# A change to a kernel

A Trainium2 kernel in raw Bass. Each change is traced through the code before it is run; then its result is given, and at the end why.

## The inputs

From the reference program:

~~~python
kernel_name = 'mk_hybrid_d1_jaxref_r4_9c7f5c'
~~~

The reference program's inputs, by name, type and shape:

~~~text
L0_attn_a_x: float32 [2, 1024, 512]
L0_attn_a_Wq: float32 [512, 512]
L0_attn_a_bq: float32 [512]
L0_attn_a_Wk: float32 [512, 512]
L0_attn_a_bk: float32 [512]
L0_attn_a_Wv: float32 [512, 512]
L0_attn_a_bv: float32 [512]
L0_attn_a_Wbeta: float32 [512, 4]
L0_attn_a_bbeta: float32 [4]
L0_attn_a_Walpha: float32 [512, 4]
L0_attn_a_balpha: float32 [4]
L0_attn_b_W_q: float32 [512, 512]
L0_attn_b_W_k: float32 [512, 512]
L0_attn_b_W_v: float32 [512, 512]
L0_attn_b_W_o: float32 [512, 512]
L0_ffn_wq_gate: int32 [1408, 512]
L0_ffn_s_gate: float32 [1408]
L0_ffn_wq_up: int32 [1408, 512]
L0_ffn_s_up: float32 [1408]
L0_ffn_wq_down: int32 [512, 1408]
L0_ffn_s_down: float32 [512]
~~~

## The kernel

This version passes the check below. Parts that the changes do not touch are left out, as marked.

~~~python
from contextlib import ExitStack
import concourse.bass as bass
from concourse import mybir
F32 = mybir.dt.float32
F32R = mybir.dt.float32r
BF16 = mybir.dt.bfloat16
F16 = mybir.dt.float16
I32 = mybir.dt.int32
ALU = mybir.AluOpType
ACT = mybir.ActivationFunctionType
AX = mybir.AxisListType
P = 128
# ... lines 13 to 22 left out
BT = 2 * GT
BTOK = BT * P
ZERO_POINT = 128.0
LN_EPS = 1e-5
# ... lines 27 to 39 left out
LO = 2.0 ** 11
# ... lines 41 to 46 left out
STAGES = [("start", 0, {2: 1, 3: 1, 4: 1, 5: 1}),
          ("A", 0, {0: 13, 1: 13, 2: 8, 3: 12, 4: 8, 5: 15, 6: 7, 7: 8}),
          ("A", 1, {0: 13, 1: 13, 2: 12, 3: 12, 4: 8, 5: 15, 6: 7, 7: 8}),
# ... lines 50 to 56 left out
def turn(phase, bank, b, i):
    total = 0
    for name, batch, uses in STAGES:
        if (name, batch) == (phase, b):
            return total + i + 1
# ... lines 62 to 70 stand in the diff
                        wqT, wkT, wvT, wo, gateT, s_gate, upT, s_up, downT, s_down, out):
    base = (nc.sbuf_base + 63) // 64 * 64
    def at(name, offset, cols, dtype=F32):
        return nc.alloc_sbuf_tensor_at(name, [P, cols], dtype, offset=base + offset)
# ... lines 75 to 88 left out
    xmv = at("xmv", W2 + 61184, 16)
    xvar = at("xvar", W2 + 61248, 8)
    xrstd = at("xrstd", W2 + 61280, 8)
    wd_scale = at("wd_scale", W2 + 61312, JT)
    wd_bias = at("wd_bias", W2 + 61376, JT)
    xn = at("xn", CONST + 2560, 2 * D)
# ... lines 95 to 98 left out
    ln_bn = at("ln_bn", CONST + 6784, 4 * 6)
    ln_mv = at("ln_mv", CONST + 6912, 4 * 2)
    ln_var = at("ln_var", CONST + 6944, 4)
    ln_rstd = at("ln_rstd", CONST + 6976, 4)
    minus_half = at("minus_half", CONST + 7008, 4)
# ... lines 104 to 238 left out
    ln_mv_done = sem("ln_mv_done")
    ln_var_done = sem("ln_var_done")
    ln_rstd_done = sem("ln_rstd_done")
    ln_xn_done = sem("ln_xn_done")
# ... lines 243 to 281 left out
    x_updated = sem("x_updated")
# ... lines 283 to 306 left out
    PREP = {"start": lambda l: (2 + l, 0), "A": lambda l: (2, l),
            "FB": lambda l: ((0, 24), (1, 20), (3, 12), (4, 10))[l],
# ... lines 309 to 311 left out
    def prep_stage(phase):
        return "F1" if phase == "FB" else phase
    def prep_batch(phase, b):
        return 1 if phase == "FB" else b
    def prep_x(phase, b, l):
        if phase in ("start", "FB"):
            tile = l
        elif l < 4:
            tile = b * BT + 4 + l
        else:
            tile = (1 - b) * BT + l - 4
        return xres[:, tile * D:(tile + 1) * D]
    def prep_col(phase, l):
        return l * P if phase in ("start", "FB") else ((l + 4) % 8) * P
    def xt_tile(t, col):
        return t[:, :].rearrange("p (k n) -> p k n", k=KT)[:, :, col:col + P]
    def prep_dest(phase, b, l, to_a, to_b):
        if phase in ("start", "A"):
            return to_a
        return to_b[0 if phase == "FB" or (b == 0 and l < 4) else 1]
# ... lines 332 to 335 left out
    def hi_read(phase, b, l):
        t = hi_tile(phase, b, l)
        return t.bitcast(F32) if phase in ("start", "A") else t
    def prepares(phase, b, l):
# ... lines 340 to 345 stand in the diff
        if blk == 0:
            return "A", 1, (2, 4 + 2 * i), (2, 5 + 2 * i)
        if blk == 2:
            return "B", 1, (0, 8 + i), (1, 8 + i)
        phase = "F1" if blk == 1 else "F2"
# ... lines 351 to 402 left out
    def updates(blk, t):
        return 8 * blk + t + 1
    def pT(i):
        return (aT_hi[:, 0:BTOK], aT_lo[:, 0:BTOK]) if i == BT - 1 else (pT_hi[:, :], pT_lo[:, :])
    def steps_of(engine, dst, src, s, c):
        return engine.tensor_tensor(dst[:, :].rearrange("p (h d) -> p h d", h=HEADS),
                                    src[:, 16 * s + 4 * c:16 * s + 4 * c + 4].bitcast(F32).unsqueeze(2)
                                    .broadcast_to([P, HEADS, P]),
                                    tri_r[:, :].bitcast(F32).unsqueeze(1).broadcast_to([P, HEADS, P]), ALU.mult)
# ... lines 412 to 425 left out
        def read_out(self, use):
            self.eng.wait_ge(drained[use[0]], self.value(use) + 1)
    block = nc.Block()
    def cols(t, i, n=D):
        return t[:, i * n:(i + 1) * n]
    with block as blk:
        @blk.sync
        def _(sp):
# ... lines 434 to 459 left out
            use = Use(sp, "A", 1)
# ... lines 461 to 475 left out
            for b in range(BATCHES):
                for t in range(BT):
                    sp.wait_ge(x_updated, updates(2 + b, t))
                    n = b * BT + t
                    sp.dma_start(out[n * P:(n + 1) * P, :], xres[:, n * D:(n + 1) * D]).then_inc(x_out, 16)
# ... lines 481 to 490 stand in the diff
                    nc.gpsimd.tensor_tensor(xrstd[:, l:l + 1], xvar[:, l:l + 1], minus_half[:, 0:1],
                                            ALU.pow).then_inc(ln_rstd_done, 1)
            def x_sums(blk, i):
                n, v = 4 * blk + i, min(blk, 1)
                pool.wait_ge(x_t2_done, n + 1)
                if n > 0:
                    pool.wait_ge(x_34_lo, n)
                nc.gpsimd.tensor_tensor(x_last[v][:, 0:2 * P], x_mid[v][:, 2 * P:4 * P], x_first[v][:, 0:2 * P],
                                        ALU.subtract).then_inc(x_t34_done, 1)
                nc.gpsimd.tensor_tensor(x_last[v][:, 2 * P:4 * P], x_first[v][:, 2 * P:4 * P],
                                        x_mid[v][:, 2 * P:4 * P], ALU.subtract).then_inc(x_t34_done, 1)
            def x_ab_low(blk, i):
                n, v = 4 * blk + i, min(blk, 1)
                pool.wait_ge(x_ab_hi, n + 1)
                nc.gpsimd.tensor_tensor(xf_cols(AB_LO, i), four(x_first[v][:, :]), xf_cols(AB_HI, i),
                                        ALU.subtract).then_inc(x_ab_lo, 1)
            def x_12_low(blk, i):
                n, v = 4 * blk + i, min(blk, 1)
                pool.wait_ge(x_12_hi, n + 1)
                nc.gpsimd.tensor_tensor(xf_cols(T12_LO, i), four(x_mid[v][:, :]), xf_cols(T12_HI, i),
                                        ALU.subtract).then_inc(x_12_lo, 1)
            nc.gpsimd.memset(wab_raw[:, :], 0.0).then_inc(wab_zero, 1)
            nc.gpsimd.memset(minus_half[:, :], -0.5).then_inc(consts_set, 1)
# ... lines 514 to 529 left out
            nc.gpsimd.tensor_scalar(after_r[:, :], tri[:, :], -1.0, 1.0, ALU.mult, ALU.add).then_inc(consts_done, 1)
            for l in (0, 2):
                pool.wait_ge(ln_var_done, l + 2)
                nc.gpsimd.tensor_tensor(ln_rstd[:, l:l + 2], ln_var[:, l:l + 2], minus_half[:, 0:2],
                                        ALU.pow).then_inc(ln_rstd_done, 2)
            pool.wait_ge(wa_hi, 1)
            low, raw = (w[:, :].rearrange("p (k n) -> p k n", k=KT)[:, :, AB:2 * AB] for w in (wab, wab_raw))
            nc.gpsimd.tensor_tensor(low, raw, low.bitcast(F32), ALU.subtract).then_inc(wab_lo_done, 1)
            for w0, ks, hi0, done in ((KT, range(KT - 1), 2, wk_lo_done), (0, range(2, KT), 2 * KT, wq_lo_done)):
                for k in ks:
                    pool.wait_ge(wa_hi, hi0 + k)
                    nc.gpsimd.tensor_tensor(cols(wqk_lo, w0 + k), cols(wqk_raw, w0 + k),
                                            cols(wqk_hi, w0 + k).bitcast(F32), ALU.subtract).then_inc(done, 1)
            for b in range(BATCHES):
                def scale_k(s, c):
# ... lines 545 to 550 left out
                    nc.gpsimd.tensor_tensor(kscale[:, r:r + 4], kscale[:, r:r + 4], minus_half[:, :],
                                            ALU.pow).then_inc(kscale_step, 1)
# ... lines 553 to 555 left out
                    nc.gpsimd.tensor_tensor(kscale[:, r:r + 4], kscale[:, r:r + 4],
                                            beta[:, 16 * s + 4 * c:16 * s + 4 * c + 4],
                                            ALU.mult).then_inc(kscale_step, 1)
                    pool.wait_ge(kscale_step, n * 3 + 3)
                    kv = cols(kn, c % 2).rearrange("p (h d) -> p h d", h=HEADS)
                    nc.gpsimd.tensor_tensor(kv, kv, kscale[:, r:r + 4].unsqueeze(2).broadcast_to([P, HEADS, P]),
                                            ALU.mult).then_inc(k_scaled, 1)
# ... lines 563 to 566 left out
                def mask_decay(s, c):
                    u = Use(pool, "A", b)
# ... lines 569 to 573 left out
                def weight_k(s, c):
# ... lines 575 to 577 left out
                    nc.gpsimd.tensor_tensor(kw[:, :].rearrange("p (h d) -> p h d", h=HEADS), kv,
                                            dv.broadcast_to([P, HEADS, P]), ALU.mult).then_inc(kw_ready, 1)
                for s in range(2):
                    if s == 0:
                        scale_k(0, 0)
                        log_steps(0, 0)
                    for c in range(4):
# ... lines 585 to 591 stand in the diff
                        if c < 3:
                            scale_k(s, c + 1)
                            log_steps(s, c + 1)
                        elif s == 0:
                            scale_k(1, 0)
                            log_steps(1, 0)
                        if b == 1 and (s, c) in X_STEPS:
                            x_sums(0, X_STEPS.index((s, c)))
                            x_ab_low(0, X_STEPS.index((s, c)))
                            x_12_low(0, X_STEPS.index((s, c)))
                        if b == 1 and (s, c) in X_STATS:
                            x_rstd(0, X_STATS.index((s, c)))
                        if b == 1 and (s, c) in ((1, 1), (1, 2)):
                            for k in (0, 1) if c == 1 else (2, 3):
                                pool.wait_ge(wqT_hi_done, k + 1)
                                nc.gpsimd.tensor_tensor(cols(qk_lo, k), cols(qk_raw, k), cols(qk_hi, k).bitcast(F32),
                                                        ALU.subtract).then_inc(wq_split, 1)
            def ffn(phase, b):
                blk = BLOCK[phase, b]
                u = Use(pool, phase, b)
                def hid_second(j):
# ... lines 613 to 617 left out
                    nc.gpsimd.tensor_tensor(hid2[:, :], up2[:, :], gate2[:, :], ALU.mult).then_inc(hid2_done, 1)
                def rest(hid, hi_done, rest_done, j, half):
                    pool.wait_ge(hi_done, JT * blk + j + 1)
                    nc.gpsimd.tensor_tensor(hid[:, :], hid[:, :], hid_part(hid_hi, j, half),
                                            ALU.subtract).then_inc(rest_done, 1)
                for j in range(JT + 2):
# ... lines 624 to 628 left out
                    if blk == 0 and j == 0:
                        Use(pool, "mid", 0).read_out((3, 1))
                        nc.gpsimd.tensor_tensor(v_scale[:, :], v_mean[:, :], minus_half[:, 0:1],
                                                ALU.pow).then_inc(v_scale_done, 1)
                    if blk == 0 and 2 <= j < 5:
                        for d in {2: (1, 3), 3: (5, 7), 4: (9,)}[j]:
                            pool.wait_ge(wd_scaled, 2)
# ... lines 636 to 648 stand in the diff
                    nc.gpsimd.tensor_tensor(cols(yt, t % 2), cols(yt, t % 2), sd_rows[:, :],
                                            ALU.mult).then_inc(y_scaled, 1)
                    if b == 0 and t in X_AFTER:
                        i = X_AFTER.index(t)
                        x_sums(blk + 1, i)
                        x_ab_low(blk + 1, i)
                        x_12_low(blk + 1, i)
            for k in range(KT):
                pool.wait_ge(vo_hi_done, 2 * k + 1)
                nc.gpsimd.tensor_tensor(cols(wvT_lo, k), cols(wvT_raw, k), cols(wvT_hi, k).bitcast(F32),
                                        ALU.subtract).then_inc(vo_split, 1)
                pool.wait_ge(vo_hi_done, 2 * k + 2)
                nc.gpsimd.tensor_tensor(wo_lo[k][:, :], wo_raw[k][:, :], wo_hi[k][:, :].bitcast(F32),
                                        ALU.subtract).then_inc(vo_split, 1)
            um = Use(pool, "mid", 0)
            um.read_out((7, 0))
# ... lines 665 to 683 stand in the diff
        def _(act):
            def split_hi(phase, b, l):
                if not prepares(phase, b, l):
                    return
# ... lines 688 to 692 left out
            def x_copy(blk, i):
                phase, b, first, _ = x_banks(blk, i)
                n = 4 * blk + i
                Use(act, phase, b).full(first)
                if n > 0:
                    act.wait_ge(x_ab_lo, n)
                    act.wait_ge(x_t34_done, 2 * n)
                nc.scalar.activation(x_first[min(blk, 1)][:, :], bank(first[0]), ACT.Copy).then_inc(drained[first[0]], 1)
            def x_highs(blk, i):
                phase, b, first, second = x_banks(blk, i)
                n, v = 4 * blk + i, min(blk, 1)
                Use(act, phase, b).full(second)
                nc.scalar.activation(x_pair(xf, B2_HI, i), bank(second[0])[:, 2 * P:4 * P].rearrange(
                    "p (k n) -> p k n", k=2), ACT.Copy).then_inc(x_b2_hi, 1)
                Use(act, phase, b).read_out(first)
                nc.scalar.activation(xf_cols(AB_HI, i), four(x_first[v][:, :]), ACT.Copy).then_inc(x_ab_hi, 1)
                act.wait_ge(x_t2_done, n + 1)
                nc.scalar.activation(xf_cols(T12_HI, i), four(x_mid[v][:, :]), ACT.Copy).then_inc(x_12_hi, 1)
# ... lines 711 to 733 left out
            for b in range(BATCHES):
                u = Use(act, "A", b)
# ... lines 736 to 748 left out
                def gate_exp(s):
                    act.wait_ge(gate_dve, b * 20 + (10 * s + 1))
                    nc.scalar.activation(g_e[:, :], g_zz[:, :], ACT.Exp, scale=-1.0).then_inc(gate_act, 1)
# ... lines 752 to 810 left out
            def ffn(phase, b, extra):
# ... lines 812 to 829 left out
                def silu1(j):
                    u.read_out(beta_use(j))
                    nc.scalar.activation(cols(gate1, j % 2), cols(gate1, j % 2), ACT.Silu,
                                         scale=sg_xs[:, j:j + 1]).then_inc(silu1_done, 1)
                def silu2(j):
                    u.read_out(delta(j, 1))
                    nc.scalar.activation(gate2[:, :], gate2[:, :], ACT.Silu,
                                         scale=sg_xs[:, j:j + 1]).then_inc(silu2_done, 1)
# ... lines 838 to 855 left out
                for t in range(BT):
# ... lines 857 to 859 left out
                    nc.scalar.activation(y_low[t % 2][:, :], bank(down_lo(t)[0]), ACT.Copy,
                                         scale=1.0 / LO).then_inc(drained[down_lo(t)[0]], 1)
# ... lines 862 to 875 left out
            def scaled_hi(use, hi, i, scale):
                nc.scalar.activation(cols(hi, i), bank(use[0]), ACT.Copy, scale=scale[:, 0:1]).then_inc(mid_hi_done, 1)
# ... lines 878 to 887 left out
            nc.scalar.activation(sg_xs[:, :], sg_col[:, :], ACT.Copy, scale=1.0 / XS).then_inc(sg_scaled, 1)
# ... lines 889 to 896 left out
            def in_first_block(j):
# ... lines 898 to 902 left out
                elif j < 5:
                    act.wait_ge(wd_scaled, 2)
                    for d in {2: (0, 2), 3: (4, 6), 4: (8, 10)}[j]:
                        act.wait_ge(da_in if d < 6 else db_in, 16)
                        nc.scalar.activation(w_down(d), codes_down(d), ACT.Identity, scale=wd_scale[:, d:d + 1],
# ... lines 908 to 911 left out
            for b in range(BATCHES):
                u = Use(act, "B", b)
                def high(dst, job):
                    u.full((job % 2, job // 2))
                    nc.scalar.activation(dst, bank(job % 2), ACT.Copy, scale=DOWN).then_inc(hi_done, 1)
                def softmax(i):
                    u.full((4, i))
                    act.wait_ge(nmax_done, b * 8 + (i + 1))
                    nc.scalar.activation(probs[:, :], bank(4, 2), ACT.Exp, scale=s_scale[:, 0:1],
                                         bias=nmax[:, i % 2:i % 2 + 1],
                                         accum_out=rowsum[:, i % 2:i % 2 + 1]).then_inc(drained[4], 1)
                def pT_high(i):
                    u.full((2, i))
                    nc.scalar.activation(pT(i)[0], bank(2, 2), ACT.Copy, scale=PS).then_inc(pT_hi_done, 1)
# ... lines 926 to 940 left out
                high(cols(v_hi, 4), 8)
                high(cols(v_hi, 5), 9)
                softmax(0)
                high(cols(v_hi, 6), 10)
# ... lines 945 to 950 stand in the diff
                            high(cols(aT_hi, m), 12 + m)
                    if i == 7 and b == 0:
# ... lines 953 to 962 stand in the diff
                    split_hi("B", b, 7)
            nc.scalar.preload_act_table(ACT.Silu)
            ffn("F2", 0, lambda j: None)
            ffn("F2", 1, lambda j: None)
        @blk.vector
        def _(dve):
            def stats(phase, b, l):
# ... lines 970 to 989 stand in the diff
                use = prep_use(phase, l)
                dve.wait_ge(xt_hi_done, hi_n(phase, b, l) + 1)
                nc.vector.tensor_tensor(lo_tile(phase, b, l),
                                        bank(use[0]).rearrange("p (k n) -> p k n", k=KT),
                                        hi_read(phase, b, l),
                                        ALU.subtract).then_inc(drained[use[0]], 1)
            def x_stats(blk, l):
                n, r = ln_n("X", blk, l), l % 4
                nc.vector.bn_stats(ln_bn[:, 6 * r:6 * r + 6], x_row(blk, l)).then_inc(ln_bn_done, 1)
                dve.wait_ge(ln_bn_done, n + 1)
                nc.vector.bn_aggr(xmv[:, 2 * l:2 * l + 2], ln_bn[:, 6 * r:6 * r + 6]).then_inc(ln_mv_done, 1)
                dve.wait_ge(ln_mv_done, n + 1)
                nc.vector.tensor_scalar(xvar[:, l:l + 1], xmv[:, 2 * l + 1:2 * l + 2], LN_EPS, XS ** -2,
                                        ALU.add, ALU.mult).then_inc(ln_var_done, 1)
            def x_normalise(blk, i):
                for l in (2 * i, 2 * i + 1):
                    dve.wait_ge(ln_rstd_done, ln_n("X", blk, l) + 1)
                    nc.vector.tensor_scalar(cols(xn, l % 2), x_row(blk, l), xmv[:, 2 * l:2 * l + 1],
                                            xrstd[:, l:l + 1], ALU.subtract, ALU.mult).then_inc(ln_xn_done, 1)
            def x_second(blk, i):
                phase, b, first, second = x_banks(blk, i)
                n, v, q = 4 * blk + i, min(blk, 1), bank(second[0])
                Use(dve, phase, b).read_out(first)
                dve.wait_ge(x_b2_hi, n + 1)
                if n > 0:
                    dve.wait_ge(x_12_lo, n)
                    dve.wait_ge(x_34_lo, n)
                nc.vector.tensor_tensor(x_mid[v][:, 0:2 * P], q[:, 0:2 * P], x_first[v][:, 0:2 * P],
                                        ALU.subtract).then_inc(x_t1_done, 1)
                dve.wait_ge(x_t1_done, n + 1)
                nc.vector.tensor_tensor(x_mid[v][:, 2 * P:4 * P], q[:, 2 * P:4 * P], x_mid[v][:, 0:2 * P],
                                        ALU.subtract).then_inc(x_t2_done, 1)
                nc.vector.tensor_tensor(x_pair(xq, 8, i), q[:, 2 * P:4 * P].rearrange("p (k n) -> p k n", k=2),
                                        x_pair(xf, B2_HI, i), ALU.subtract).then_inc(drained[second[0]], 1)
            def x_34_low(blk, i):
                n, v = 4 * blk + i, min(blk, 1)
                dve.wait_ge(x_34_hi, n + 1)
                nc.vector.tensor_tensor(x_34_lo_cols(i), two_two(x_last[v][:, :]),
                                        xf[:, T34_HI * GROUP:(T34_HI + 4) * GROUP]
                                        .rearrange("p (g k n) -> p g k n", g=2, k=2)[:, :, :, i * P:(i + 1) * P],
                                        ALU.subtract).then_inc(x_34_lo, 1)
            def stats_pair(l):
                for r in (l, l + 1):
                    dve.wait_ge(x_in[r], 16)
                    nc.vector.bn_stats(ln_bn[:, 6 * r:6 * r + 6], xres[:, r * D:(r + 1) * D]).then_inc(ln_bn_done, 1)
                for r in (l, l + 1):
                    dve.wait_ge(ln_bn_done, r + 1)
                    nc.vector.bn_aggr(ln_mv[:, 2 * r:2 * r + 2], ln_bn[:, 6 * r:6 * r + 6]).then_inc(ln_mv_done, 1)
                dve.wait_ge(ln_mv_done, l + 2)
                var = ln_mv[:, 2 * l:2 * l + 4].rearrange("p (r two) -> p r two", two=2)[:, :, 1]
                nc.vector.tensor_scalar(ln_var[:, l:l + 2], var, LN_EPS, None, ALU.add).then_inc(ln_var_done, 2)
            stats_pair(0)
            stats_pair(2)
            normalise("start", 0, 0)
            normalise("start", 0, 1)
            for l in (2, 3):
                Use(dve, "start", 0).full((l, 0))
                normalise("start", 0, l)
# ... lines 1048 to 1050 left out
            nc.vector.tensor_tensor(cols(wqk_lo, 2 * KT - 1), cols(wqk_raw, 2 * KT - 1),
                                    cols(wqk_hi, 2 * KT - 1).bitcast(F32), ALU.subtract).then_inc(wk_lo_done, 1)
            for k in range(KT):
                dve.wait_ge(wa_hi, 2 + KT + k)
                nc.vector.tensor_tensor(cols(wv_lo, k), cols(wv_raw, k), cols(wv_hi, k).bitcast(F32),
                                        ALU.subtract).then_inc(wv_lo_done, 1)
# ... lines 1057 to 1059 left out
            for k in range(2):
                nc.vector.tensor_tensor(cols(wqk_lo, k), cols(wqk_raw, k), cols(wqk_hi, k).bitcast(F32),
                                        ALU.subtract).then_inc(wq_lo_done, 1)
            dve.wait_ge(rows_in, 4 * 16)
            for b in range(BATCHES):
# ... lines 1065 to 1069 left out
                def k_out(s, c):
                    use = k_job(s, c)
                    u.full(use)
                    nc.vector.tensor_tensor(cols(kn, c % 2), bank(use[0]), bk_rows[:, :],
                                            ALU.add).then_inc(drained[use[0]], 1)
                def v_out(s, c):
                    use = v_job(s, c)
                    u.full(use)
                    nc.vector.tensor_tensor(cols(vn, c % 2), bank(use[0]), bv_rows[:, :],
                                            ALU.add).then_inc(drained[use[0]], 1)
# ... lines 1080 to 1169 left out
                for s in range(2):
                    for c in range(4):
# ... lines 1172 to 1205 left out
                        for k in G_STEPS.get((b, s, c), ()):
                            dve.wait_ge(g_in, 16)
                            nc.vector.tensor_scalar(cols(w_gu, k, HID), cols(codes_gu, k, HID), -ZERO_POINT,
                                                    None, ALU.add).then_inc(gu_ready, 1)
                        for k in U_STEPS.get((b, s, c), ()):
                            dve.wait_ge(u_in, 16)
                            if k < 2:
                                nc.vector.scalar_tensor_tensor(out=cols(w_gu, 4 + k, HID), in0=cols(codes_gu, k, HID),
                                                               scalar=-2 * ZERO_POINT, in1=cols(codes_gu, 2 + k, HID),
                                                               op0=ALU.add, op1=ALU.add).then_inc(gu_ready, 1)
                            else:
                                nc.vector.tensor_scalar(cols(w_gu, 4 + k, HID), cols(codes_gu, k, HID), -ZERO_POINT,
                                                        None, ALU.add).then_inc(gu_ready, 1)
                        if c == 3 and s == 0:
                            gate_c(1)
                            log_steps(1, 0)
                            if b == 0:
                                u.read_out((7, 3))
                                for l in range(4, 8):
                                    stats("A", b, l)
                        if pair is not None:
                            x_34_low(0, pair)
                        if b == 1 and (s, c) in X_STATS:
                            i = X_STATS.index((s, c))
                            if i == 0:
                                Use(dve, "A", 0).read_out((7, 7))
                                dve.wait_ge(gu_ready, 8)
                            x_stats(0, 2 * i)
                            x_stats(0, 2 * i + 1)
            def ffn(phase, b, extra):
                blk = BLOCK[phase, b]
                u = Use(dve, phase, b)
                def gate_first(j):
# ... lines 1239 to 1242 left out
                    nc.vector.tensor_tensor(cols(gate1, j % 2), bank(2), acc1[:, :], ALU.add).then_inc(drained[2], 1)
                def up_second(j):
# ... lines 1245 to 1249 left out
                    nc.vector.scalar_tensor_tensor(out=up2[:, :], in0=bank(3 + j % 2), scalar=su_c[:, j:j + 1],
                                                   in1=acc3[:, :], op0=ALU.mult,
                                                   op1=ALU.add).then_inc(drained[3 + j % 2], 1)
                def gate_second(j):
# ... lines 1254 to 1258 left out
                    nc.vector.tensor_tensor(gate2[:, :], bank(3 + j % 2), cols(acc2, j % 2),
                                            ALU.add).then_inc(drained[3 + j % 2], 1)
                def hid_first(j):
# ... lines 1262 to 1266 left out
                    nc.vector.scalar_tensor_tensor(out=hid1[:, :], in0=bank(j % 2), scalar=su_c[:, j:j + 1],
                                                   in1=cols(gate1, j % 2), op0=ALU.mult,
                                                   op1=ALU.mult).then_inc(drained[j % 2], 1)
                def high(hid, hi_done, j, half):
# ... lines 1271 to 1273 left out
                    nc.vector.tensor_scalar(hid_part(hid_hi, j, half), hid[:, :], ROUND, -ROUND,
                                            ALU.add, ALU.add).then_inc(hi_done, 1)
                for j in range(JT + 2):
                    if 1 < j:
# ... lines 1278 to 1283 stand in the diff
                        dve.wait_ge(hid2_done, JT * blk + j - 1)
                        high(hid2, hid2_hi_done, j - 2, 1)
                    if 0 < j < JT + 1:
                        up_second(j - 1)
# ... lines 1288 to 1291 left out
                def add_y(t):
# ... lines 1293 to 1295 left out
                    nc.vector.tensor_tensor(xs, xs, cols(yt, t % 2), ALU.add).then_inc(x_updated, 1)
                def x_before(t):
                    if b == 0 and t in X_AFTER:
                        x_normalise(blk + 1, X_AFTER.index(t))
                    if blk == 1 and t in X_AFTER:
                        l = X_AFTER.index(t)
                        if l == 0:
                            dve.wait_ge(x_updated, updates(0, 7))
                        stats("FB", 0, l)
                        normalise("FB", 0, l)
                def x_after(t):
                    if b == 0 and t in X_AFTER:
                        x_second(blk + 1, X_AFTER.index(t))
                    if blk == 1 and t in X_AFTER:
                        split_lo("FB", 0, X_AFTER.index(t))
                for t in range(BT):
                    n = BT * blk + t
# ... lines 1313 to 1315 left out
                    if n > 1:
                        dve.wait_ge(x_updated, n - 1)
                    nc.vector.tensor_tensor(cols(yt, t % 2), bank(down_hi(t)[0]), y_low[t % 2][:, :],
                                            ALU.add).then_inc(drained[down_hi(t)[0]], 1)
# ... lines 1320 to 1326 left out
            def mean_square(use, ssq_mean):
                um.full(use)
                nc.vector.tensor_scalar(ssq_mean[:, :], bank(use[0])[:, 0:1], NORM ** -2, 1e-36,
                                        ALU.mult, ALU.max).then_inc(drained[use[0]], 1)
            def scaled_lo(use, lo, hi, i, scale, n):
                dve.wait_ge(mid_hi_done, n + 1)
                nc.vector.scalar_tensor_tensor(out=cols(lo, i), in0=bank(use[0]), scalar=scale[:, 0:1],
                                               in1=cols(hi, i), op0=ALU.mult,
                                               op1=ALU.subtract).then_inc(drained[use[0]], 1)
            def weight_sums(c0, c1, n):
                def two(t, first):
                    return t[:, first * HID:(first + 2) * HID].rearrange("p (k n) -> p k n", k=2)[:, :, c0:c1]
                nc.vector.tensor_tensor(two(w_s, 0), two(w_gu, 4), two(w_gu, 0), ALU.subtract).then_inc(ws_ready, 1)
                dve.wait_ge(ws_ready, n + 1)
                nc.vector.tensor_tensor(two(w_s, 2), two(w_gu, 6), two(w_s, 0), ALU.subtract).then_inc(ws_ready, 1)
                nc.vector.tensor_tensor(two(w_s, 4), two(w_gu, 2), two(w_s, 0), ALU.subtract).then_inc(ws_ready, 1)
            for k in range(KT):
                dve.wait_ge(wk_hi_done, k + 1)
                nc.vector.tensor_tensor(cols(qk_lo, KT + k), cols(qk_raw, KT + k), cols(qk_hi, KT + k).bitcast(F32),
                                        ALU.subtract).then_inc(wk_split, 1)
            Use(dve, "A", 1).read_out((7, 7))
            dve.wait_ge(cols_in, 32)
            nc.vector.memset(pow_mask[:, :], 0x7F800000).then_inc(p2_step, 1)
            nc.vector.tensor_tensor(p2[:, :], sg_col[:, :], su_col[:, :], ALU.mult).then_inc(p2_step, 1)
# ... lines 1351 to 1356 left out
            nc.vector.tensor_scalar(wd_scale[:, :], p2[:, :], 1.0 / HS, None, ALU.mult).then_inc(wd_scaled, 1)
            nc.vector.tensor_scalar(wd_bias[:, :], p2[:, :], -ZERO_POINT / HS, None, ALU.mult).then_inc(wd_scaled, 1)
            dve.wait_ge(p2_step, 5)
            nc.vector.scalar_tensor_tensor(out=su_c[:, :], in0=su_col[:, :], scalar=HS / XS, in1=p2_inv[:, :],
                                           op0=ALU.mult, op1=ALU.mult).then_inc(su_scaled, 1)
# ... lines 1362 to 1366 left out
            nc.vector.tensor_scalar(s_scale[:, :], g_inv[:, :], SCALE / (DOWN * XS * XS), None,
                                    ALU.mult).then_inc(scales_step, 1)
            nc.vector.tensor_scalar(s_minus[:, :], g_inv[:, :], -SCALE / (DOWN * XS * XS), None,
                                    ALU.mult).then_inc(scales_step, 1)
# ... lines 1371 to 1374 left out
            def in_first_block(j):
                if j == 0:
                    mean_square((3, 1), v_mean)
                    dve.wait_ge(v_scale_done, 1)
                    nc.vector.tensor_scalar(o_scale[:, :], v_scale[:, :], PS * XS * DOWN, None,
                                            ALU.mult).then_inc(scales_step, 1)
# ... lines 1381 to 1386 left out
            dve.wait_ge(x_updated, updates(1, 7))
            for b in range(BATCHES):
                row0 = b * (BT * D)
                u = Use(dve, "B", b)
                def low(dst, hi, job):
                    dve.wait_ge(hi_done, b * 16 + (job + 1))
                    nc.vector.scalar_tensor_tensor(out=dst, in0=bank(job % 2), scalar=DOWN, in1=hi, op0=ALU.mult,
                                                   op1=ALU.subtract).then_inc(drained[job % 2], 1)
                def row_max(i):
                    r = slice(i % 2, i % 2 + 1)
                    u.full((4, i))
                    nc.vector.reduce_max(smax[:, r], bank(4, 2), AX.X).then_inc(smax_done, 1)
                    dve.wait_ge(smax_done, b * 8 + (i + 1))
                    nc.vector.tensor_scalar(nmax[:, r], smax[:, r], s_minus[:, 0:1], None,
                                            ALU.mult).then_inc(nmax_done, 1)
                def pT_low(i):
                    dve.wait_ge(pT_hi_done, b * 8 + (i + 1))
                    nc.vector.scalar_tensor_tensor(out=pT(i)[1], in0=bank(2, 2), scalar=PS, in1=pT(i)[0],
                                                   op0=ALU.mult, op1=ALU.subtract).then_inc(drained[2], 1)
                def out_add(i):
                    r = slice(i % 2, i % 2 + 1)
                    u.read_out((4, i))
                    nc.vector.tensor_scalar(den[:, r], rowsum[:, r], o_scale[:, 0:1], None,
                                            ALU.mult).then_inc(den_done, 1)
                    dve.wait_ge(den_done, b * 8 + (i + 1))
                    nc.vector.reciprocal(rden[:, r], den[:, r]).then_inc(rden_done, 1)
                    dve.wait_ge(rden_done, b * 8 + (i + 1))
                    u.full((6 + i % 2, 2 + i // 2))
# ... lines 1415 to 1431 stand in the diff
                normalise("B", b, 2)
                split_lo("B", b, 1)
                normalise("B", b, 3)
                low(cols(v_lo, 2), cols(v_hi, 2), v_job_b(b, 2))
# ... lines 1436 to 1444 left out
                low(cols(v_lo, 7), cols(v_hi, 7), 11)
                pT_low(0)
                for i in range(1, 7):
                    row_max(i)
# ... lines 1449 to 1471 stand in the diff
                if b == 0:
                    split_lo("B", b, 4)
# ... lines 1474 to 1482 stand in the diff
                    split_lo("B", b, 7)
                else:
                    x_34_low(2, 3)
                out_add(7)
# ... lines 1487 to 1491 left out
        def _(pe):
# ... lines 1493 to 1503 left out
            def turn_tile(phase, b, l):
# ... lines 1505 to 1507 left out
                pe.wait_ge(ln_xn_done, ln_n(phase, b, l) + 1)
                Use(pe, prep_stage(phase), prep_batch(phase, b)).free(use)
                for k in range(KT):
                    last = nc.tensor.transpose(bank(use[0])[:, k * P:(k + 1) * P],
                                               xn[:, (l % 2) * D + k * P:(l % 2) * D + (k + 1) * P], ident[:, :])
                last.then_inc(filled[use[0]], 1)
            def turn_x(blk, i, half):
                phase, b, first, second = x_banks(blk, i)
                use = second if half else first
                pe.wait_ge(ln_xn_done, ln_n("X", blk, 2 * i + half) + 1)
                Use(pe, phase, b).free(use)
                for k in range(KT):
                    last = nc.tensor.transpose(bank(use[0])[:, k * P:(k + 1) * P],
                                               xn[:, half * D + k * P:half * D + (k + 1) * P], ident[:, :])
# ... lines 1522 to 1524 left out
            def warm_up(times):
                for _ in range(times):
# ... lines 1527 to 1532 left out
            for b in range(BATCHES):
                u = Use(pe, "A", b)
# ... lines 1535 to 1651 left out
                            turn_tile("A", b, 4 * s + 2 * c)
# ... lines 1653 to 1660 left out
                            turn_tile("A", b, 4 * s + 2 * c + 1)
                        if (s, c) == (1, 3) and own:
                            turn_tile("A", b, 7)
# ... lines 1664 to 1736 left out
                        turn_tile("FB", 0, X_AFTER.index(t))
# ... lines 1738 to 1765 left out
            for l in range(4):
                Use(pe, "F1", 1).read_out(prep_use("FB", l))
            for b in range(BATCHES):
# ... lines 1769 to 1771 left out
                def values(i):
                    job = v_job_b(b, i)
                    u.free((job % 2, job // 2))
                    for k in range(KT):
                        xh, xl = xb(k, i * P, P)
                        mm(bank(job % 2), xh, cols(wvo_hi, k), k == 0, False)
                        mm(bank(job % 2), xh, cols(wvo_lo, k), False, False)
                        last = mm(bank(job % 2), xl, cols(wvo_hi, k), False, k == KT - 1)
                    last.then_inc(filled[job % 2], 1)
# ... lines 1781 to 1802 left out
                def attend(i, t0=0, t1=BT):
                    if i == 0:
                        for job in (10, 11):
                            u.read_out((job % 2, job // 2))
                    use = (6 + i % 2, 2 + i // 2)
                    if t0 == 0:
                        u.read_out((2, i))
                        u.free(use)
                    ph, pl = pT(i)
                    for t in range(t0, t1):
                        left, vh, vl = slice(t * P, (t + 1) * P), cols(v_hi, t), cols(v_lo, t)
                        mm(bank(use[0]), ph[:, left], vh, t == 0, False)
                        mm(bank(use[0]), ph[:, left], vl, False, False)
                        last = mm(bank(use[0]), pl[:, left], vh, False, t == BT - 1)
                    if t1 == BT:
                        last.then_inc(filled[use[0]], 1)
                if b == 0:
                    queries(0)
                values(0)
                values(1)
                turn_tile("B", b, 0)
                turn_tile("B", b, 1)
                u.free((4, 0))
                values(2)
                u.free((5, 0))
                values(3)
                turn_tile("B", b, 2)
# ... lines 1830 to 1839 stand in the diff
                turn_probs(0)
                for i in range(1, 7):
# ... lines 1842 to 1851 stand in the diff
                    turn_tile("B", b, 4)
                    turn_tile("B", b, 5)
                else:
                    turn_x(2, 3, 0)
                    turn_x(2, 3, 1)
                attend(6, 0, 4)
                turn_probs(7)
                attend(6, 4, 8)
                if b == 0:
                    turn_tile("B", b, 6)
                    turn_tile("B", b, 7)
                attend(7)
# ... lines 1864 to 1894 left out
~~~

## The check

Each version is built for the chip and then run in the instruction-level simulator with its race detector on. The run must end, and the outputs must be finite and agree with the reference within bounds. A version can fail by a data race, a semaphore race, a deadlock, NaN or inf, wrong values, a read of memory that it has not written, or a refusal by the build. The simulator fills memory that was never written with NaN and refuses most reads of bytes that still belong to an earlier tile.

## Change 1, to the kernel above

~~~diff
--- before.py
+++ after.py
@@ -62,9 +62,10 @@
         total += uses.get(bank, 0)
     raise ValueError(phase)
 LN_ORDER = ([("start", 0, l) for l in range(4)] + [("A", 0, l) for l in range(8)] + [("A", 1, l) for l in range(4)]
-            + [("X", 0, l) for l in range(8)] + [("X", 1, l) for l in range(8)] + [("FB", 0, l) for l in range(4)]
-            + [("B", 0, l) for l in range(8)] + [("B", 1, l) for l in range(4)]
+            + [("X", 0, l) for l in range(8)] + [("X", 1, l) for l in range(8)] + [("B", 0, l) for l in range(4)]
+            + [("FB", 0, l) for l in range(4)] + [("B", 0, l) for l in range(4, 8)] + [("B", 1, l) for l in range(4)]
             + [("X", 2, l) for l in range(8)] + [("X", 3, l) for l in range(8)])
+OWN = [("FB", 0, l) for l in range(4)] + [("B", 0, l) for l in range(4)]
 HI_ORDER = [key for key in LN_ORDER if key[0] != "X"]
 BLOCK = {("F1", 0): 0, ("F1", 1): 1, ("F2", 0): 2, ("F2", 1): 3}
 def hybrid_layer_kernel(nc, x, wq, wk, wv, w_ab, bq, bk, bv, b_ab,
@@ -340,6 +341,14 @@
         return phase != "B" or b == 0 or l < 4
     def ln_n(phase, b, l):
         return LN_ORDER.index((phase, b, l))
+    def slots(phase, b, l):
+        if phase == "B" and l < 4:
+            r = 4 * b + l
+            return (xmv[:, 2 * r:2 * r + 1], xmv[:, 2 * r:2 * r + 2], xmv[:, 2 * r + 1:2 * r + 2],
+                    xvar[:, r:r + 1], xrstd[:, r:r + 1])
+        r = l % 4
+        return (ln_mv[:, 2 * r:2 * r + 1], ln_mv[:, 2 * r:2 * r + 2], ln_mv[:, 2 * r + 1:2 * r + 2],
+                ln_var[:, r:r + 1], ln_rstd[:, r:r + 1])
     def hi_n(phase, b, l):
         return HI_ORDER.index((phase, b, l))
     def x_banks(blk, i):
@@ -481,10 +490,10 @@
             sp.wait_ge(x_out, 4 * GT * 16)
         @blk.gpsimd
         def _(pool):
-            def rstd(n, slot):
-                pool.wait_ge(ln_var_done, n + 1)
-                nc.gpsimd.tensor_tensor(ln_rstd[:, slot:slot + 1], ln_var[:, slot:slot + 1],
-                                        minus_half[:, 0:1], ALU.pow).then_inc(ln_rstd_done, 1)
+            def rstd(phase, b, l):
+                pool.wait_ge(ln_var_done, ln_n(phase, b, l) + 1)
+                _, _, _, var, inv = slots(phase, b, l)
+                nc.gpsimd.tensor_tensor(inv, var, minus_half[:, 0:1], ALU.pow).then_inc(ln_rstd_done, 1)
             def x_rstd(blk, i):
                 for l in (2 * i, 2 * i + 1):
                     pool.wait_ge(ln_var_done, ln_n("X", blk, l) + 1)
@@ -585,7 +594,7 @@
                         if c == 0:
                             for l in range(4 * s, 4 * s + 4):
                                 if b == 0 or l < 4:
-                                    rstd(ln_n("A", b, l), l % 4)
+                                    rstd("A", b, l)
                         if (s, c) != (1, 3):
                             mask_decay(s, c)
                             weight_k(s, c)
@@ -636,13 +645,15 @@
                             pool.wait_ge(da_in if d < 6 else db_in, 16)
                             nc.gpsimd.tensor_scalar(w_down(d), codes_down(d), -ZERO_POINT, wd_scale[:, d:d + 1],
                                                     ALU.add, ALU.mult).then_inc(wd_ready_pool, 1)
+                    if blk == 1 and 1 < j < 6:
+                        rstd(*OWN[j + 2])
                     if b == 0 and j in (2, 4, 6, 8):
                         x_rstd(blk + 1, (j - 2) // 2)
                 for t in range(BT):
                     n = BT * blk + t
                     if blk == 1 and t in X_AFTER:
                         l = X_AFTER.index(t)
-                        rstd(ln_n("FB", 0, l), l % 4)
+                        rstd("FB", 0, l)
                     u.read_out(down_hi(t))
                     if n == 0:
                         pool.wait_ge(sd_in, 16)
@@ -665,19 +676,16 @@
             nc.gpsimd.tensor_tensor(g_scale[:, :], g_mean[:, :], minus_half[:, 0:1], ALU.pow).then_inc(g_scale_done, 1)
             ffn("F1", 0)
             ffn("F1", 1)
-            for l in range(8):
-                rstd(ln_n("B", 0, l), l % 4)
+            for l in range(4, 8):
+                rstd("B", 0, l)
             for l in range(4):
-                rstd(ln_n("B", 1, l), l % 4)
+                rstd("B", 1, l)
             for i in range(4):
                 x_rstd(2, i)
-                if i > 0:
-                    x_sums(2, i - 1)
-                    x_ab_low(2, i - 1)
-                    x_12_low(2, i - 1)
-            x_sums(2, 3)
-            x_ab_low(2, 3)
-            x_12_low(2, 3)
+            for i in range(4):
+                x_sums(2, i)
+                x_ab_low(2, i)
+                x_12_low(2, i)
             ffn("F2", 0)
             ffn("F2", 1)
         @blk.scalar
@@ -945,6 +953,8 @@
                 high(cols(v_hi, 7), 11)
                 pT_high(0)
                 for i in range(1, 8):
+                    if i > 3 and b == 1:
+                        x_copy(2, i - 4)
                     softmax(i)
                     if i == 3:
                         for m in range(4):
@@ -953,10 +963,9 @@
                         split_hi("B", b, 4)
                         split_hi("B", b, 5)
                     if i > 3 and b == 1:
-                        x_copy(2, i - 4)
+                        x_highs(2, i - 4)
                     pT_high(i)
                     if i > 3 and b == 1:
-                        x_highs(2, i - 4)
                         x_34_high(2, i - 4)
                 if b == 0:
                     split_hi("B", b, 6)
@@ -970,20 +979,20 @@
                 if not prepares(phase, b, l):
                     return
                 n, r = ln_n(phase, b, l), l % 4
+                _, both, spread, var, _ = slots(phase, b, l)
                 nc.vector.bn_stats(ln_bn[:, 6 * r:6 * r + 6], prep_x(phase, b, l)).then_inc(ln_bn_done, 1)
                 dve.wait_ge(ln_bn_done, n + 1)
-                nc.vector.bn_aggr(ln_mv[:, 2 * r:2 * r + 2], ln_bn[:, 6 * r:6 * r + 6]).then_inc(ln_mv_done, 1)
+                nc.vector.bn_aggr(both, ln_bn[:, 6 * r:6 * r + 6]).then_inc(ln_mv_done, 1)
                 dve.wait_ge(ln_mv_done, n + 1)
                 scale = 1.0 if phase in ("start", "A") else XS
-                nc.vector.tensor_scalar(ln_var[:, r:r + 1], ln_mv[:, 2 * r + 1:2 * r + 2], LN_EPS, scale ** -2,
-                                        ALU.add, ALU.mult).then_inc(ln_var_done, 1)
+                nc.vector.tensor_scalar(var, spread, LN_EPS, scale ** -2, ALU.add, ALU.mult).then_inc(ln_var_done, 1)
             def normalise(phase, b, l):
                 if not prepares(phase, b, l):
                     return
-                n, r = ln_n(phase, b, l), l % 4
-                dve.wait_ge(ln_rstd_done, n + 1)
-                nc.vector.tensor_scalar(cols(xn, l % 2), prep_x(phase, b, l), ln_mv[:, 2 * r:2 * r + 1],
-                                        ln_rstd[:, r:r + 1], ALU.subtract, ALU.mult).then_inc(ln_xn_done, 1)
+                mean, _, _, _, inv = slots(phase, b, l)
+                dve.wait_ge(ln_rstd_done, ln_n(phase, b, l) + 1)
+                nc.vector.tensor_scalar(cols(xn, l % 2), prep_x(phase, b, l), mean, inv, ALU.subtract,
+                                        ALU.mult).then_inc(ln_xn_done, 1)
             def split_lo(phase, b, l):
                 if not prepares(phase, b, l):
                     return
@@ -1278,6 +1287,10 @@
                         gate_second(j - 2)
                     if b == 0 and 1 < j < 10:
                         x_stats(blk + 1, j - 2)
+                    if blk == 1 and 1 < j < 6:
+                        if j == 2:
+                            dve.wait_ge(x_updated, updates(0, 7))
+                        stats(*OWN[j + 2])
                     if j < JT:
                         gate_first(j)
                     if 1 < j:
@@ -1415,17 +1428,13 @@
                     xs = xres[:, bass.ds(row0 + i * D, D)]
                     nc.vector.scalar_tensor_tensor(out=xs, in0=bank(6 + i % 2), scalar=rden[:, r], in1=xs,
                                                    op0=ALU.mult, op1=ALU.add).then_inc(drained[6 + i % 2], 1)
-                stats("B", b, 0)
-                stats("B", b, 1)
-                normalise("B", b, 0)
-                normalise("B", b, 1)
                 def query_lows():
                     for m in range(4):
                         low(cols(aT_lo, m), cols(aT_hi, m), q_job(b, 0, m))
+                normalise("B", b, 0)
+                normalise("B", b, 1)
                 if b == 0:
                     query_lows()
-                stats("B", b, 2)
-                stats("B", b, 3)
                 low(cols(v_lo, 0), cols(v_hi, 0), v_job_b(b, 0))
                 low(cols(v_lo, 1), cols(v_hi, 1), v_job_b(b, 1))
                 split_lo("B", b, 0)
@@ -1449,23 +1458,26 @@
                     if i == 3:
                         for m in range(4):
                             low(cols(aT_lo, m), cols(aT_hi, m), 12 + m)
+                    if b == 1 and i > 3:
+                        x_second(2, i - 4)
+                        x_normalise(2, i - 3)
                     out_add(i - 1)
                     pT_low(i)
-                    if b == 0 and i in (4, 5):
-                        stats("B", b, 2 * i - 4)
-                        stats("B", b, 2 * i - 3)
+                    if b == 0 and i < 5:
+                        phase_b, l = (0, 2 * i + 2) if i < 3 else (1, 2 * i - 6)
+                        stats("B", phase_b, l)
+                        stats("B", phase_b, l + 1)
                     if b == 0 and i == 6:
                         normalise("B", b, 4)
                         normalise("B", b, 5)
-                    if b == 1 and i > 3:
-                        x_second(2, i - 4)
-                    if b == 1 and i > 2:
-                        if i == 3:
+                    if b == 1 and i < 4:
+                        if i == 1:
                             Use(dve, "B", 0).read_out((6, 5))
                             Use(dve, "B", 0).read_out((7, 5))
-                        x_stats(2, 2 * i - 6)
-                        x_stats(2, 2 * i - 5)
-                        x_normalise(2, i - 3)
+                        for l in ((0, 1, 2), (3, 4, 5), (6, 7))[i - 1]:
+                            x_stats(2, l)
+                        if i == 3:
+                            x_normalise(2, 0)
                     if b == 1 and i > 3:
                         x_34_low(2, i - 4)
                 row_max(7)
@@ -1474,9 +1486,9 @@
                     normalise("B", b, 6)
                     split_lo("B", b, 5)
                     normalise("B", b, 7)
+                else:
+                    x_second(2, 3)
                 pT_low(7)
-                if b == 1:
-                    x_second(2, 3)
                 out_add(6)
                 if b == 0:
                     split_lo("B", b, 6)
@@ -1830,10 +1842,12 @@
                 turn_tile("B", b, 3)
                 if b == 1:
                     queries(0)
+                u.read_out((6, 0))
+                u.read_out((7, 0))
+                values(4)
+                values(5)
                 u.read_out((6, 1))
                 u.read_out((7, 1))
-                values(4)
-                values(5)
                 scores(0)
                 values(6)
                 values(7)
@@ -1842,10 +1856,10 @@
                     scores(i)
                     if i == 3:
                         queries(1)
-                    attend(i - 1)
                     if b == 1 and i > 3:
                         turn_x(2, i - 4, 0)
                         turn_x(2, i - 4, 1)
+                    attend(i - 1)
                     turn_probs(i)
                 scores(7)
                 if b == 0:
~~~

### Trace

1. The hunks in diff order:
   - `LN_ORDER`: `("B", 0, 0..3)` moves ahead of `("FB", 0, 0..3)`. `OWN` is new, and `HI_ORDER` still derives from `LN_ORDER`.
   - `slots` is new: B with l < 4 uses `xmv`, `xvar`, `xrstd` slot 4b+l; all others use `ln_mv`, `ln_var`, `ln_rstd` slot l % 4 (two columns per slot in `xmv` and `ln_mv`).
   - Pool `rstd` takes (phase, b, l), and its A calls are rewritten.
   - Pool ffn: `rstd(*OWN[j + 2])` in block 1 for j = 2..5, and the FB calls are rewritten.
   - Pool tail: only B 4..7 of batch 0 and B 0..3 of batch 1 remain, and the X2 sums follow all four `x_rstd`.
   - ACT: `x_copy` goes before `softmax(i)`, `x_highs` before `pT_high(i)`.
   - DVE `stats` and `normalise` go through `slots`.
   - DVE ffn: `stats(*OWN[j + 2])` in block 1.
   - DVE B: the early stats are removed, later stats are rescheduled, and `x_second`, `x_stats`, `x_normalise` move.
   - PE B: `read_out` of (6,0) and (7,0) guard values 4 and 5, and `turn_x` goes before `attend`.

2. Numbering of `LN_ORDER`. start takes 0..3, A batch 0 takes 4..11, A batch 1 takes 12..15, X0 takes 16..23, X1 takes 24..31. Before the change FB took 32..35 and B batch 0 took 36..43. After it B 0..3 takes 32..35, FB takes 36..39, B 4..7 takes 40..43, B batch 1 takes 44..47, X2 takes 48..55. In `HI_ORDER`, without X, B 0..3 takes 16..19 and FB takes 20..23 (formerly 16..19).

3. Does the stats order match? In block 1 at j = 2, `OWN[4]` is ("B",0,0), and at j = 5 `OWN[7]` is ("B",0,3). The FB stats come later, in `x_before`. X1 was measured in block 0. So `ln_bn_done`, `ln_mv_done` and `ln_var_done` reach 33..36 for B and 37..40 for FB, which is exactly n + 1. Pool raises `ln_rstd_done` in the same order: B in its j loop, FB in its t loop. These four counters agree with the new list.

4. Are the bytes of the early B stats ready? `prep_x("B",0,l)` is tile 4 + l of batch 0. The wait is `x_updated >= updates(0,7)` = 8, so all eight tiles of block 0 are in. FB reads tiles 0..3 under the same wait. The slots are `xmv` columns 0..7, last used for X1 rows 0..3. `x_normalise(1, i)` read these in block 0 after `ln_rstd_done`, and `x_second(1, i)` afterwards waits `x_b2_hi`, which descends from the transposes of those rows. That reuse is covered.

5. Does Pool wait on DVE in a circle at j = 2? DVE issues `gate_second(0)`, then stats for B 0, before its wait on `hid2_done`. Stats wait only on DVE's own counters and on `x_updated` 8, raised in block 0. Pool's `rstd` needs `ln_var_done` 33, which DVE reaches without Pool's later work. No circle appears in the printed lines.

6. Which order do the normalisations take? They raise `ln_xn_done`, each by 1. `stats` was moved early for B 0..3, but `normalise("B", b, 0)` is still in DVE's B batch loop, after both ffn calls of F1. `x_before` in block 1 still runs `stats("FB", 0, l)` and `normalise("FB", 0, l)` together. Increments so far: start 4, A 12, X0 8, X1 8 (two per `x_normalise(blk + 1, i)`, four times), total 32. `normalise("FB",0,0)` first waits `ln_rstd_done` 37, which Pool meets by step 3, and then raises `ln_xn_done` to 33, not 37.

7. Who reads that counter for FB? `turn_tile` has `pe.wait_ge(ln_xn_done, ln_n(phase, b, l) + 1)`, and PE calls `turn_tile("FB", 0, X_AFTER.index(t))`. For l = 0 it waits for 37. Before the change it waited for 33. Could DVE supply four more increments without PE? After FB 0 it sums tile t into `yt` and calls `x_after(t)`, which runs `split_lo("FB", 0, 0)`. That has `dve.wait_ge(xt_hi_done, hi_n(phase, b, l) + 1)`, now 20 + 1 = 21. Only start's 4 and A's 12 have been raised, so the counter stands at 16. ACT's high of FB 0 would make 17, and it depends on the transpose PE has not issued.

8. Can another path raise `xt_hi_done` to 21? That needs five more highs. Each high copies a transposed tile, and PE is stopped in its in-order stream before the first FB tile. Even if PE had transposed FB 0, the count would be 17 while DVE waits for 21, and FB 1 is normalised only in a later `x_before`, behind that wait. The two faults are independent, and each stops the kernel. ACT's own waits in `split_hi` are left out, but no ACT work can invent a transposed tile.

9. Could DVE already have normalised a B tile before block 1's t loop? The diff adds no `normalise` to the j loop, only `stats(*OWN[j + 2])` and, at j = 2, the wait on `x_updated`. The printed `normalise("B", b, 0)` comes after `dve.wait_ge(x_updated, updates(1, 7))`, i.e. 16, which needs block 1 finished. So the missing increments lie behind the blocked point.

10. Remaining places, briefly. Pool's `x_rstd(2, 0..3)` now wait up to `ln_var_done` 56, and DVE issues all eight `x_stats(2, l)` at i = 1..3, before any `x_second(2, ...)` needs Pool's sums. ACT's `x_copy(2, i-4)` precedes `softmax(i)`, and PE issues `scores(i)` and then `turn_x` before `attend(i-1)`, so it is fed. B 4..7 in `ln_mv` slots 0..3 are measured after FB has been normalised. `stats("B", 1, l)` at i = 3, 4 gives 45..48 in order, with `xmv` columns 8..15 inside the 16-column tensor. None of this is reached.

11. Weighing. The new operands are [P,1] and [P,2] SBUF views of existing tensors, so the build has nothing to object to. No earlier race shows up in the changed lines. The first failure is in the down loop of block F1 batch 1: PE waits for `ln_xn_done` 37 at a count of at most 33, and DVE waits for `xt_hi_done` 21 at 16. This holds on every schedule, and the forecast is a hang.

Verdict before the run: it deadlocks (chance of passing: 3 in 100).

### Result

The version deadlocked.

~~~text
DeadlockException: Deadlock detected!
simulate(): machine quiescent with 23 timeline(s) still parked — deadlock:
  core 0 I-2103: parked on SemWait { wait: SyncWait { sync_type: semaphore, id: 100, ant_name: Some("psum_filled0"), wait_mode: sem_ge_imm, wait_value: Some(78), wait_reg: None }, receive_overhead_ns: 8 }
  core 0 I-238: parked on SemWait { wait: SyncWait { sync_type: semaphore, id: 192, ant_name: Some("x_updated"), wait_mode: sem_ge_imm, wait_value: Some(17), wait_reg: None }, receive_overhead_ns: 0 }
  core 0 I-4180: parked on SemWait { wait: SyncWait { sync_type: semaphore, id: 153, ant_name: Some("xt_hi_done"), wait_mode: sem_ge_imm, wait_value: Some(21), wait_reg: None }, receive_overhead_ns: 7 }
  core 0 I-8275: parked on SemWait { wait: SyncWait { sync_type: semaphore, id: 152, ant_name: Some("ln_xn_done"), wait_mode: sem_ge_imm, wait_value: Some(37), wait_reg: None }, receive_overhead_ns: 12 }
  core 0 I-886: parked on SemWait { wait: SyncWait { sync_type: semaphore, id: 150, ant_name: Some("ln_var_done"), wait_mode: sem_ge_imm, wait_value: Some(38), wait_reg: None }, receive_overhead_ns: 35 }
[cut]
~~~

## Trying a fix

Steps 6 to 8 found this fault: `I-8275` is PE's wait for `ln_xn_done` 37, and `I-4180` is DVE's for `xt_hi_done` 21. Normalise, transpose and high still take FB before B; a repair must number `ln_xn_done` and `HI_ORDER` that way, while statistics keep `LN_ORDER`.

~~~diff
--- before.py
+++ after.py
@@ -67,5 +67,6 @@
             + [("X", 2, l) for l in range(8)] + [("X", 3, l) for l in range(8)])
 OWN = [("FB", 0, l) for l in range(4)] + [("B", 0, l) for l in range(4)]
-HI_ORDER = [key for key in LN_ORDER if key[0] != "X"]
+XN_ORDER = LN_ORDER[:32] + OWN + LN_ORDER[40:]
+HI_ORDER = [key for key in XN_ORDER if key[0] != "X"]
 BLOCK = {("F1", 0): 0, ("F1", 1): 1, ("F2", 0): 2, ("F2", 1): 3}
 def hybrid_layer_kernel(nc, x, wq, wk, wv, w_ab, bq, bk, bv, b_ab,
@@ -1518,5 +1519,5 @@
                     return
                 use = prep_use(phase, l)
-                pe.wait_ge(ln_xn_done, ln_n(phase, b, l) + 1)
+                pe.wait_ge(ln_xn_done, XN_ORDER.index((phase, b, l)) + 1)
                 Use(pe, prep_stage(phase), prep_batch(phase, b)).free(use)
                 for k in range(KT):
~~~

FB 0 now waits for `ln_xn_done` 33 and `xt_hi_done` 17, B 0 for 37 and 21, as the streams raise them. The X positions are equal in both lists, so `turn_x` stands. The printed order of X2 work in batch 1 shows no circle. What remains is the unreached part: the bytes behind `xmv`, `xvar` and `xrstd` are now held from F1 into B, and a left-out tensor or a left-out use of `ln_n` could clash. Chance of passing: 82 in 100.

The patched version passed the check.

The run confirms that separate numbering for `ln_xn_done` and `xt_hi_done` ends the stop, and that the X2 order, never reached before, runs clean; the patched version was not run on a chip. It cures the fault, adds no wait and gives up none of the early statistics. The slice bounds 32 and 40 are tied to `LN_ORDER` as written. `turn_x` needs no change, since X keys keep their index.

## Why change 1 failed

One index must be the true order of every counter that it numbers. The rule comes from the code: each wait asks for an index plus one, and each stage raises its counter by one for each item, in the order in which the items are issued. Before the change all stages took FB ahead of B, so one list served them. A chip would hang too, since by the code the increments that these waits need lie behind the waits themselves.

The trace in hindsight. The forecast before the run was right. Steps 6 and 7 decided it, and step 9 showed that the B increments lie behind the stop. The message prints the waited values; the counts reached come from the code.

The recount gives FB 36..39 in `LN_ORDER`, FB 20..23 in `HI_ORDER`, `updates(1,7)` = 16 and X2's last `ln_var_done` target 56.

Step 8 rested partly on the left-out body of `split_hi`; the parked wait of DVE agrees with it. Pool's wait for `ln_var_done` 38 shows that the four early B statistics and FB 0 were measured, which settles the doubt of step 5. The second fault of step 8, the `xt_hi_done` target, is mended in the patched version through `HI_ORDER`. Step 10's B-phase accesses were first reached there, and they passed.

To carry over. When one order list numbers several semaphores and only some stages of an item move earlier, count each stage's increments (statistics, normalise, high part) against its own wait; the list should match the issue order of all of them, or each order needs its own list. A target that is too high hangs when the missing increments lie behind the wait, and one that is too low can let the wait pass before its own item is done.
